# A change to a kernel

A Trainium2 kernel in Tile for eight cores. Each change is traced through the code before it is run; then its result is given, and at the end why.

## The inputs

From the reference program:

~~~python
kernel_name = 'mk_sandwich_d1_jaxref_r8_2f93e9'
_drawn_inputs = setup_float32
def setup_float32(seed: int=0):
    np.random.seed(seed)
    _w = jnp.asarray
    def _L0_attn_setup():
        import math
        import jax, jax.numpy as jnp
        import numpy as np
        N_HEAD = 16
        key = jax.random.key(0)
        k1, k2, k3, k4 = jax.random.split(key, 4)
        B, T, C, R = (4, 256, 128, 64)
        std = 0.02
        return {'hidden_states': jax.random.normal(k1, (B, T, C), dtype=jnp.float32), 'W_basis': jax.random.normal(k2, (R, C), dtype=jnp.float32) * std, 'W_v': jax.random.normal(k3, (C, C), dtype=jnp.float32) * std, 'b_v': jnp.zeros((C,), dtype=jnp.float32), 'W_o': jax.random.normal(k4, (C, C), dtype=jnp.float32) * std, 'b_o': jnp.zeros((C,), dtype=jnp.float32)}
    _L0_attn_in = _L0_attn_setup()
    def _L0_ffn_setup():
        import jax, jax.numpy as jnp
        import numpy as np
        D_IN, D_HID = (128, 512)
        def _ternary(key, shape):
            return jax.random.randint(key, shape, -1, 2).astype(jnp.float32)
        def _tlin(x, w, s):
            return jnp.einsum('bsi,oi->bso', x, w) * s
        key = jax.random.key(0)
        ks = jax.random.split(key, 12)
        inv = lambda fan: 1.0 / np.sqrt(fan).astype(np.float32)
        return {'x': jax.random.normal(ks[0], (4, 256, D_IN), dtype=jnp.float32), 'w1_w': _ternary(ks[1], (D_HID, D_IN)), 'w1_s': jax.random.uniform(ks[2], (D_HID,), dtype=jnp.float32) * inv(D_IN), 'w2_w': _ternary(ks[3], (D_HID, D_IN)), 'w2_s': jax.random.uniform(ks[4], (D_HID,), dtype=jnp.float32) * inv(D_IN), 'h1_w': _ternary(ks[5], (D_HID, D_HID)), 'h1_s': jax.random.uniform(ks[6], (D_HID,), dtype=jnp.float32) * inv(D_HID), 'h2_w': _ternary(ks[7], (D_HID, D_HID)), 'h2_s': jax.random.uniform(ks[8], (D_HID,), dtype=jnp.float32) * inv(D_HID), 'w3_w': _ternary(ks[9], (D_IN, D_HID)), 'w3_s': jax.random.uniform(ks[10], (D_IN,), dtype=jnp.float32) * inv(D_HID)}
    _L0_ffn_in = _L0_ffn_setup()
    _d = {'L0_attn_hidden_states': _L0_attn_in['hidden_states'], 'L0_attn_W_basis': _L0_attn_in['W_basis'], 'L0_attn_W_v': _L0_attn_in['W_v'], 'L0_attn_b_v': _L0_attn_in['b_v'], 'L0_attn_W_o': _L0_attn_in['W_o'], 'L0_attn_b_o': _L0_attn_in['b_o'], 'L0_ffn_w1_w': _L0_ffn_in['w1_w'], 'L0_ffn_w1_s': _L0_ffn_in['w1_s'], 'L0_ffn_w2_w': _L0_ffn_in['w2_w'], 'L0_ffn_w2_s': _L0_ffn_in['w2_s'], 'L0_ffn_h1_w': _L0_ffn_in['h1_w'], 'L0_ffn_h1_s': _L0_ffn_in['h1_s'], 'L0_ffn_h2_w': _L0_ffn_in['h2_w'], 'L0_ffn_h2_s': _L0_ffn_in['h2_s'], 'L0_ffn_w3_w': _L0_ffn_in['w3_w'], 'L0_ffn_w3_s': _L0_ffn_in['w3_s']}
    _x0 = _d['L0_attn_hidden_states']
    _d['L0_attn_hidden_states'] = jax.random.normal(jax.random.fold_in(jax.random.key(0), 1), (8, 1024, 128), dtype=_x0.dtype)
    del _x0
    return _d
def setup_float32(seed=0):
    import zlib
    import numpy as np
    out = dict(_drawn_inputs(seed))
    spreads = {'L0_attn_b_v': (0.0, 0.1), 'L0_attn_b_o': (0.0, 0.1)}
    factors = {}
    for name, (base, spread) in spreads.items():
        noise = np.random.default_rng([zlib.crc32(name.encode()), seed]).standard_normal(out[name].shape)
        drawn = base * np.exp(spread * noise) if base else spread * noise
        out[name] = jnp.asarray(drawn.astype(out[name].dtype))
    for name, factor in factors.items():
        out[name] = (out[name] * factor).astype(out[name].dtype)
    return out
def setup_inputs():
    return {k: jnp.asarray(v).astype(jnp.bfloat16) for k, v in setup_float32(0).items()}
~~~

## The kernel

This version passes the check below.

~~~python
import math
from contextlib import ExitStack
import concourse.bass as bass
import concourse.tile as tile
from concourse import mybir
from concourse.libnrt import PhysicalAddress, get_dma_mask_from_physical, logical_to_physical_core_id
BF = mybir.dt.bfloat16
F32 = mybir.dt.float32
I32 = mybir.dt.int32
ACT = mybir.ActivationFunctionType
ALU = mybir.AluOpType
AX = mybir.AxisListType
ENG = mybir.EngineType
EPS = 1e-5
NEG = -1e30
SAFE_SUM = 1e7
PIECES = [(0, 4), (4, 6), (6, 7), (7, 8)]
def input_shard_spec():
    rank = ("core_a", "core_b", "hbm")
    spec = {"L0_attn_hidden_states": (rank, None, None)}
    for nm in ("h1", "h2"):
        spec[f"L0_ffn_{nm}_w"] = (rank[1:], rank[0])
        spec[f"L0_ffn_{nm}_s"] = (rank[1:],)
    for nm in ("w1", "w2"):
        spec[f"L0_ffn_{nm}_w"] = (rank[1:], None)
        spec[f"L0_ffn_{nm}_s"] = (rank[1:],)
    return spec
def kernel(tc, ins, outs):
    nc = tc.nc
    x = ins["L0_attn_hidden_states"]
    out = outs[0]
    w = {k[3:]: v for k, v in ins.items()}
    with ExitStack() as es:
        const = es.enter_context(tc.tile_pool(name="const", bufs=1))
        work = es.enter_context(tc.tile_pool(name="work", bufs=4))
        small = es.enter_context(tc.tile_pool(name="small", bufs=8))
        psp = es.enter_context(tc.tile_pool(name="psp", bufs=8, space=bass.MemoryType.PSUM))
        dram = es.enter_context(tc.tile_pool(name="dram", bufs=1, space=bass.MemoryType.DRAM))
        es.enter_context(tc.manual_schedule(engines={ENG.PE, ENG.Activation, ENG.DVE, ENG.Pool, ENG.SP}))
        def bank(nm, shape, dt=F32):
            return psp.tile(shape, dt, name=nm, tag="ps")
        x_sb = const.tile([128, 8, 128], BF, name="x_sb")
        xv = x[0].rearrange("(t p) c -> p t c", p=128)
        wb = const.tile([64, 128], BF, name="wb")
        wo = const.tile([128, 128], BF, name="wo")
        wv = const.tile([128, 128], BF, name="wv")
        hn = const.tile([128, 2, 256], BF, name="hn")
        wn = const.tile([128, 2, 128], BF, name="wn")
        w3n = const.tile([128, 512], BF, name="w3n")
        scl = const.tile([128, 4], BF, name="scl")
        vec = {}
        def load_vec(nm, eng=nc.sync):
            vb = const.tile([128, 1], BF, name="vb_" + nm)
            eng.dma_start(out=vb[:], in_=w[nm][:].rearrange("(p t) -> p t", t=1))
            vec[nm] = vb
        nc.sync.dma_start(out=x_sb[:, 0:2, :], in_=xv[:, 0:2, :])
        nc.scalar.dma_start(out=wv[:], in_=w["attn_W_v"][:, :])
        nc.sync.dma_start(out=x_sb[:, 2:4, :], in_=xv[:, 2:4, :])
        nc.scalar.dma_start(out=wo[:], in_=w["attn_W_o"][:, :])
        nc.scalar.preload_act_table_set("natural_log_exp_and_others")
        load_vec("attn_b_v", nc.scalar)
        load_vec("attn_b_o", nc.scalar)
        nc.sync.dma_start(out=wb[:], in_=w["attn_W_basis"][:, :])
        nc.sync.dma_start(out=x_sb[:, 4:8, :], in_=xv[:, 4:8, :])
        for i, nm in enumerate(("ffn_h1", "ffn_h2", "ffn_w1", "ffn_w2")):
            nc.sync.dma_start(out=scl[:, i:i + 1], in_=w[nm + "_s"][:].rearrange("(p t) -> p t", t=1))
        for i, nm in enumerate(("ffn_h1", "ffn_h2", "ffn_w1", "ffn_w2")):
            nc.sync.dma_start(out=hn[:, i, :] if i < 2 else wn[:, i - 2, :], in_=w[nm + "_w"][:, :])
        load_vec("ffn_w3_s")
        nc.sync.dma_start(out=w3n[:], in_=w["ffn_w3_w"][:, :])
        mine = const.tile([128, 640], BF, name="mine")
        wall = const.tile([128, 8, 640], BF, name="wall")
        half = nc.scalar.partition_id() // 4
        recvs = [dram.tile([8, (b - a) * 128, 128], BF, name=f"recv{a}") for a, b in PIECES]
        cc = es.enter_context(tc.collective(replica_groups=[list(range(8))], shared_outs=[wall[:]] + [r[:] for r in recvs], sems=1 + len(PIECES)))
        warm = const.tile([128, 512], BF, name="warm")
        nc.vector.memset(warm[:], 0.0)
        ones = const.tile([128, 128], BF, name="ones")
        nc.vector.memset(ones[:], 1.0)
        neg = const.tile([128, 128], BF, name="neg")
        nc.vector.memset(neg[:], -1.0 / 128)
        epst = const.tile([128, 1], F32, name="epst")
        nc.vector.memset(epst[:], EPS)
        mhalf = const.tile([128, 2], F32, name="mhalf")
        nc.vector.memset(mhalf[:], -0.5)
        onef = const.tile([128, 1], F32, name="onef")
        nc.vector.memset(onef[:], 1.0)
        ident = const.tile([128, 128], BF, name="ident")
        nc.gpsimd.affine_select(out=ident[:], in_=ones[:], pattern=[[-1, 128]], compare_op=ALU.is_equal,
                                fill=0.0, base=0, channel_multiplier=1)
        cent = const.tile([128, 128], BF, name="cent")
        nc.gpsimd.affine_select(out=cent[:], in_=neg[:], pattern=[[-1, 128]], compare_op=ALU.not_equal,
                                fill=1.0 - 1.0 / 128, base=0, channel_multiplier=1)
        va = const.tile([128, 8, 130], BF, name="va")
        nc.gpsimd.memset(va[:, :, 128:129], 1.0)
        wps = bank("warmps", [128, 512])
        def keep_warm(n, cols=512):
            for _ in range(n):
                nc.tensor.matmul(wps[:, 0:cols], lhsT=warm[:, 0:128], rhs=warm[:, 0:cols], start=True, stop=True)
        keep_warm(5)
        xT = const.tile([128, 1024], BF, name="xT")
        LT = const.tile([64, 1024], BF, name="LT")
        mv0 = const.tile([128, 8, 2], F32, name="mv0")
        rs0 = const.tile([128, 8], F32, name="rs0")
        lvw = const.tile([128, 192], BF, name="lvw")
        dg = const.tile([128, 8, 128], BF, name="dg")
        def x_stats(t0, t1):
            sts = []
            for t in range(t0, t1):
                st = small.tile([128, 6], F32, name="st0")
                nc.vector.bn_stats(out=st[:], in_=x_sb[:, t, :])
                sts.append(st)
            for t in range(t0, t1):
                nc.vector.bn_aggr(out=mv0[:, t, :], in_=sts[t - t0][:])
        def x_rstd(c):
            d = rs0[:, c * 4:c * 4 + 4]
            nc.scalar.activation(out=d, in_=mv0[:, c * 4:c * 4 + 4, 1], func=ACT.Ln, bias=epst[:])
            nc.scalar.activation(out=d, in_=d, func=ACT.Exp, scale=-0.5)
        def x_diag(c):
            for t in range(c * 4, c * 4 + 4):
                nc.vector.tensor_scalar(out=dg[:, t, :], in0=ident[:], scalar1=rs0[:, t:t + 1], scalar2=None, op0=ALU.mult)
        def x_cols(t0, t1):
            ps = bank("xps", [128, 512])
            n = (t1 - t0) * 128
            for u, t in enumerate(range(t0, t1)):
                nc.tensor.matmul(ps[:, u * 128:(u + 1) * 128], lhsT=x_sb[:, t, :], rhs=dg[:, t, :], start=True, stop=True)
            nc.scalar.copy(xT[:, t0 * 128:t1 * 128], ps[:, 0:n])
        def latent(t0, t1):
            ps = bank("lps", [64, 512])
            n = (t1 - t0) * 128
            nc.tensor.matmul(ps[:, 0:n], lhsT=lvw[:, 0:64], rhs=xT[:, t0 * 128:t1 * 128], start=True, stop=True)
            nc.scalar.copy(LT[:, t0 * 128:t1 * 128], ps[:, 0:n])
        vps = [None, None]
        def values_mm(c):
            vps[c] = bank("vps", [128, 4, 128])
            for u in range(4):
                t = c * 4 + u
                nc.tensor.matmul(vps[c][:, u, :], lhsT=xT[:, t * 128:(t + 1) * 128], rhs=lvw[:, 64:192], start=True, stop=True)
        x_stats(0, 4)
        junk = const.tile([128, 128], BF, name="junk")
        nm = const.tile([128, 1], F32, name="negm")
        nc.scalar.activation(out=junk[:], in_=wv[:], func=ACT.Copy, scale=-1.0 / 128, accum_out=nm[:])
        wvc = const.tile([128, 128], BF, name="wvc")
        nc.scalar.activation(out=wvc[:], in_=wv[:], func=ACT.Identity, bias=nm[:])
        x_rstd(0)
        aps = bank("aps", [128, 512])
        wbps = bank("wbps", [128, 512])
        woT = const.tile([128, 128], BF, name="woT")
        wbT = const.tile([128, 64], BF, name="wbT")
        nc.tensor.matmul(wbps[:, 0:64], lhsT=wb[:], rhs=ident[0:64, 0:64], start=True, stop=True)
        nc.tensor.matmul(aps[:, 0:128], lhsT=wo[:], rhs=cent[:], start=True, stop=True)
        nc.vector.tensor_copy(wbT[:], wbps[:, 0:64])
        nc.scalar.copy(woT[:], aps[:, 0:128])
        nc.tensor.matmul(wbps[:, 64:128], lhsT=cent[:], rhs=wbT[:], start=True, stop=True)
        nc.vector.tensor_copy(lvw[:, 0:64], wbps[:, 64:128])
        x_diag(0)
        nc.tensor.matmul(aps[:, 128:256], lhsT=wvc[:], rhs=woT[:], start=True, stop=True)
        nc.scalar.copy(lvw[:, 64:192], aps[:, 128:256])
        keep_warm(1, 128)
        bias = const.tile([128, 128], F32, name="bias")
        def bias_row():
            nc.tensor.matmul(aps[:, 256:384], lhsT=vec["attn_b_v"][:].to_broadcast([128, 128]), rhs=woT[:], start=True, stop=False)
            nc.tensor.matmul(aps[:, 256:384], lhsT=vec["attn_b_o"][:].to_broadcast([128, 128]), rhs=cent[:], start=False, stop=True)
            nc.vector.tensor_copy(bias[:], aps[:, 256:384])
        def values(c):
            q = slice(c * 4, c * 4 + 4)
            nc.vector.tensor_tensor(out=va[:, q, 0:128], in0=vps[c][:], in1=bias[:].unsqueeze(1).to_broadcast([128, 4, 128]), op=ALU.add)
        dsc = const.tile([128, 4, 128], BF, name="dsc")
        dw3 = const.tile([128, 128], BF, name="dw3")
        w3T = const.tile([128, 4, 128], BF, name="w3T")
        act, dve = nc.scalar.copy, nc.vector.tensor_copy
        def scale_diag():
            nc.gpsimd.tensor_tensor(out=dsc[:], in0=ident[:].unsqueeze(1).to_broadcast([128, 4, 128]),
                                    in1=scl[:].unsqueeze(2).to_broadcast([128, 4, 128]), op=ALU.mult)
        def share_weights():
            ps = bank("wt", [128, 512])
            for i in range(2):
                for k in range(2):
                    nc.tensor.matmul(ps[:, (i * 2 + k) * 128:(i * 2 + k + 1) * 128], lhsT=hn[:, i, k * 128:(k + 1) * 128], rhs=dsc[:, i, :],
                                     start=True, stop=True)
            pw = bank("wtw", [128, 256])
            for i in range(2):
                nc.tensor.matmul(pw[:, i * 128:(i + 1) * 128], lhsT=wn[:, i, :], rhs=dsc[:, 2 + i, :], start=True, stop=True)
            nc.scalar.copy(mine[:, 0:512], ps[:])
            nc.scalar.copy(mine[:, 512:640], pw[:, bass.ds(half * 128, 128)])
            cc.remote_dma_broadcast_einops(wall[:], mine[:], remote_sem=cc.sems[0], repeat="R p f -> S p R f")
            cc.wait_inc(cc.sems[0], 16, acquire=[wall[:]])
        def hcols(layer, k, o):
            a = layer * 256 + (k % 2) * 128
            return wall[:, (k // 2) * 4 + o, a:a + 128]
        H1, H2 = 0, 1
        def prep_w3(e):
            ps = bank("w3p", [128, 4, 128])
            for i in range(4):
                nc.tensor.matmul(ps[:, i, :], lhsT=w3n[:, i * 128:(i + 1) * 128], rhs=dw3[:], start=True, stop=True)
            e(w3T[:], ps[:])
        pT = const.tile([128, 36 * 128], BF, name="pT")
        GROUPS = [[(0, 0, 1), (1, 0, 2)], [(2, 0, 3)], [(3, 0, 4)], [(4, 0, 4)], [(5, 0, 4)], [(4, 4, 5), (5, 4, 6)],
                  [(6, 0, 4)], [(7, 0, 4)], [(6, 4, 7)], [(7, 4, 8)]]
        pos = {}
        for grp in GROUPS:
            for j, i0, i1 in grp:
                for i in range(i0, i1):
                    pos[j, i] = len(pos) * 128
        def pblk(j, i, n=1):
            return pT[:, pos[j, i]:pos[j, i] + n * 128]
        xr = const.tile([128, 8, 128], BF, name="xr")
        xc = const.tile([128, 8, 128], BF, name="xc")
        xrc = const.tile([128, 8, 128], BF, name="xrc")
        xh = const.tile([128, 8, 128], BF, name="xh")
        xT2 = const.tile([128, 1024], BF, name="xT2")
        sall = const.tile([128, 8], F32, name="sall")
        hh = [const.tile([128, 4, 512], BF, name=f"hh{c}") for c in range(2)]
        ys = [None] * 4
        def lcol(t0, t1):
            return LT[:, t0 * 128:t1 * 128]
        def scores(gi):
            sk = bank("sk", [128, 512])
            n = 0
            for j, i0, i1 in GROUPS[gi]:
                for i in range(i0, i1):
                    nc.tensor.matmul(sk[:, n:n + 128], lhsT=lcol(i, i + 1), rhs=lcol(j, j + 1), start=True, stop=True)
                    n += 128
            j, i0, _ = GROUPS[gi][0]
            nc.scalar.activation(out=pblk(j, i0, n // 128), in_=sk[:, 0:n], func=ACT.Exp, scale=0.125)
        def masks(gi):
            for j, i0, i1 in GROUPS[gi]:
                if i1 == j + 1:
                    nc.gpsimd.affine_select(out=pblk(j, j), in_=pblk(j, j), pattern=[[1, 128]], compare_op=ALU.is_ge, fill=0.0, base=0,
                                            channel_multiplier=-1)
        def safe_scores(j, mq, mk):
            m2 = small.tile([128, 2], F32, name="m2")
            nb = (j + 4) // 4
            for b in range(nb):
                i0, i1 = b * 4, min(j + 1, b * 4 + 4)
                sq = bank("sq", [128, 512])
                n = (i1 - i0) * 128
                nc.tensor.matmul(sq[:, 0:n], lhsT=lcol(j, j + 1), rhs=lcol(i0, i1), start=True, stop=i1 <= j)
                if i1 == j + 1:
                    nc.tensor.matmul(sq[:, n - 128:n], lhsT=ident[:], rhs=mq[:], start=False, stop=True)
                nc.vector.tensor_reduce(out=m2[:, b:b + 1], in_=sq[:, 0:n], axis=AX.X, op=ALU.max, negate=True)
            if nb == 2:
                nc.vector.tensor_tensor(out=m2[:, 0:1], in0=m2[:, 0:1], in1=m2[:, 1:2], op=ALU.min)
            dm = work.tile([128, 128], BF, name="dm")
            nc.vector.tensor_scalar(out=dm[:], in0=ident[:], scalar1=m2[:, 0:1], scalar2=None, op0=ALU.mult)
            for b in range(nb):
                i0, i1 = b * 4, min(j + 1, b * 4 + 4)
                sk = bank("sks", [128, 512])
                n = (i1 - i0) * 128
                for i in range(i0, i1):
                    sl = sk[:, (i - i0) * 128:(i - i0 + 1) * 128]
                    nc.tensor.matmul(sl, lhsT=lcol(i, i + 1), rhs=lcol(j, j + 1), start=True, stop=False)
                    nc.tensor.matmul(sl, lhsT=ones[:], rhs=dm[:], start=False, stop=i != j)
                    if i == j:
                        nc.tensor.matmul(sl, lhsT=ident[:], rhs=mk[:], start=False, stop=True)
                nc.scalar.activation(out=pblk(j, i0, i1 - i0), in_=sk[:, 0:n], func=ACT.Exp, scale=0.125)
        def attend(pr):
            if ys[pr] is None:
                ys[pr] = bank("y", [128, 2, 129])
            for u in range(2):
                j = pr * 2 + u
                for i in range(j + 1):
                    nc.tensor.matmul(ys[pr][:, u, :], lhsT=pblk(j, i), rhs=va[:, i, 0:129], start=i == 0, stop=i == j)
        def sums(pr):
            nc.vector.tensor_copy(sall[:, pr * 2:pr * 2 + 2], ys[pr][:, :, 128])
        rsl = [None] * 4
        def pool_rstd(dst, var, eng=None):
            if eng:
                ve = small.tile([128, 2], F32, name="ve")[:, 0:var.shape[-1]]
                eng.tensor_scalar(out=ve, in0=var, scalar1=EPS, scalar2=None, op0=ALU.add)
                var = ve
            nc.gpsimd.tensor_tensor(out=dst, in0=var, in1=mhalf[:, 0:var.shape[-1]], op=ALU.pow)
        def mean_square(dst, src):
            sq = work.tile([128, 128], BF, name="sq")
            nc.scalar.activation(out=sq[:], in_=src, func=ACT.Square, scale=1.0 / math.sqrt(128.0), accum_out=dst)
        def norm1(pr):
            mv = small.tile([128, 2, 2], F32, name="mv1")
            s = sall[:, pr * 2:pr * 2 + 2]
            s2 = small.tile([128, 2], F32, name="s2")
            sts = []
            for u in range(2):
                st = small.tile([128, 6], F32, name="st1")
                nc.vector.bn_stats(out=st[:], in_=ys[pr][:, u, 0:128])
                sts.append(st)
            nc.vector.scalar_tensor_tensor(out=s2[:], in0=s, scalar=EPS, in1=s, op0=ALU.mult, op1=ALU.mult)
            for u in range(2):
                nc.vector.bn_aggr(out=mv[:, u, :], in_=sts[u][:])
            nc.vector.tensor_tensor(out=s2[:], in0=s2[:], in1=mv[:, :, 1], op=ALU.add)
            rsl[pr] = small.tile([128, 2], F32, name="rs1")
            pool_rstd(rsl[pr][:], s2[:])
        def norm2(pr, by_act):
            var = small.tile([128, 2, 2], F32, name="mv2")
            for u in range(2):
                t = pr * 2 + u
                nc.vector.scalar_tensor_tensor(out=xrc[:, t, :], in0=ys[pr][:, u, 0:128], scalar=rsl[pr][:, u:u + 1], in1=xc[:, t, :],
                                               op0=ALU.mult, op1=ALU.add)
                if by_act:
                    mean_square(var[:, u, 1:2], xrc[:, t, :])
            if not by_act:
                sts = []
                for u in range(2):
                    st = small.tile([128, 6], F32, name="st2")
                    nc.vector.bn_stats(out=st[:], in_=xrc[:, pr * 2 + u, :])
                    sts.append(st)
                for u in range(2):
                    nc.vector.bn_aggr(out=var[:, u, :], in_=sts[u][:])
            rsl[pr] = small.tile([128, 2], F32, name="rs2")
            pool_rstd(rsl[pr][:], var[:, :, 1], nc.gpsimd if by_act else nc.vector)
        def normed_rows(pr, eng):
            for u in range(2):
                t = pr * 2 + u
                if eng == "dve":
                    nc.vector.tensor_scalar(out=xh[:, t, :], in0=xrc[:, t, :], scalar1=rsl[pr][:, u:u + 1], scalar2=None, op0=ALU.mult)
                else:
                    nc.gpsimd.tensor_tensor(out=xh[:, t, :], in0=xrc[:, t, :], in1=rsl[pr][:, u:u + 1].to_broadcast([128, 128]), op=ALU.mult)
        def normed_cols(pr, eng):
            tp = bank("tp", [128, 256], BF)
            for u in range(2):
                nc.tensor.transpose(tp[:, u * 128:(u + 1) * 128], xh[:, pr * 2 + u, :], ident[:])
            eng(xT2[:, pr * 256:(pr + 1) * 256], tp[:])
        def mu_of(c):
            return mv0[:, c * 4:c * 4 + 4, 0].unsqueeze(2).to_broadcast([128, 4, 128])
        def residual_rows(c):
            q = slice(c * 4, c * 4 + 4)
            nc.gpsimd.tensor_tensor(out=xr[:, q, :], in0=xrc[:, q, :], in1=mu_of(c), op=ALU.add)
        def centred_rows(c):
            q = slice(c * 4, c * 4 + 4)
            nc.gpsimd.tensor_tensor(out=xc[:, q, :], in0=x_sb[:, q, :], in1=mu_of(c), op=ALU.subtract)
        def glu(c):
            cols = slice(c * 512, (c + 1) * 512)
            for o in range(4):
                p1 = bank("p1", [128, 512])
                nc.tensor.matmul(p1[:], lhsT=wall[:, o, 512:640], rhs=xT2[:, cols], start=True, stop=True)
                g = work.tile([128, 512], BF, name="g")
                nc.scalar.activation(out=g[:], in_=p1[:], func=ACT.Silu)
                p2 = bank("p2", [128, 512])
                nc.tensor.matmul(p2[:], lhsT=wall[:, 4 + o, 512:640], rhs=xT2[:, cols], start=True, stop=True)
                nc.vector.tensor_tensor(out=hh[c][:, o, :], in0=p2[:], in1=g[:], op=ALU.mult)
        x_cols(0, 2)
        x_cols(2, 4)
        latent(0, 2)
        latent(2, 4)
        x_stats(4, 8)
        bias_row()
        scores(0)
        x_rstd(1)
        masks(0)
        values_mm(0)
        values(0)
        x_diag(1)
        scores(1)
        scores(2)
        x_cols(4, 8)
        latent(4, 8)
        centred_rows(0)
        masks(1)
        masks(2)
        scale_diag()
        values_mm(1)
        attend(0)
        sums(0)
        norm1(0)
        share_weights()
        scores(3)
        attend(1)
        sums(1)
        norm1(1)
        values(1)
        scores(4)
        scores(5)
        masks(5)
        scores(6)
        norm2(0, False)
        scores(7)
        scores(8)
        masks(8)
        scores(9)
        masks(9)
        norm2(1, False)
        nc.scalar.preload_act_table_set("silu_and_others")
        centred_rows(1)
        attend(2)
        normed_rows(0, "dve")
        sums(2)
        normed_cols(0, dve)
        attend(3)
        normed_rows(1, "dve")
        sums(3)
        normed_cols(1, dve)
        residual_rows(0)
        nc.gpsimd.tensor_tensor(out=dw3[:], in0=cent[:], in1=vec["ffn_w3_s"][:].to_broadcast([128, 128]), op=ALU.mult)
        norm1(2)
        norm1(3)
        o_sb = const.tile([128, 8, 128], BF, name="o_sb")
        a1 = [const.tile([128, 4, 512], BF, name=f"a1{c}") for c in range(2)]
        a2 = [const.tile([128, 4, 512], BF, name=f"a2{c}") for c in range(2)]
        def hidden_mm(src, wT, o, c0, n):
            p = bank("p", [128, 512])
            for k in range(4):
                nc.tensor.matmul(p[:, 0:n], lhsT=hcols(wT, k, o), rhs=src[:, k, c0:c0 + n], start=k == 0, stop=k == 3)
            return p
        def hidden_act(p, dst, o, c0, n):
            nc.scalar.activation(out=dst[:, o, c0:c0 + n], in_=p[:, 0:n], func=ACT.Gelu)
        def hidden(src, wT, dst, c0, n):
            for o in range(4):
                hidden_act(hidden_mm(src, wT, o, c0, n), dst, o, c0, n)
        xr2 = const.tile([128, 6, 128], BF, name="xr2")
        def regroup(t0, t1):
            rows = dram.tile([(t1 - t0) * 128, 128], BF, name=f"rows{t0}")
            nc.sync.dma_start(out=rows[:, :].rearrange("(t p) c -> p t c", p=128), in_=xr[:, t0:t1, :])
            nc.sync.dma_start(out=xr2[:, t0:t1, :], in_=rows[:, :].rearrange("(p u) c -> p u c", p=128))
        def project(t0, t1, piece):
            z = bank("z", [128, 2, 128])
            p0, p1 = piece
            n = p1 - p0
            c = p0 // 4
            a = (p0 % 4) * 128
            for i, t in enumerate(range(t0, t1)):
                for k in range(4):
                    nc.tensor.matmul(z[:, i, :], lhsT=a2[c][:, k, a:a + n * 128][:, t - p0::n], rhs=w3T[:, k, :], start=k == 0, stop=k == 3)
            return z, t0, t1, small.tile([128, 2], F32, name="rs3")
        def stats3(*zs):
            for z, t0, t1, rs in zs:
                n = t1 - t0
                mv = small.tile([128, 2, 2], F32, name="mv3")
                sts = []
                for i in range(n):
                    st = small.tile([128, 6], F32, name="st3")
                    nc.vector.bn_stats(out=st[:], in_=z[:, i, :])
                    sts.append(st)
                for i in range(n):
                    nc.vector.bn_aggr(out=mv[:, i, :], in_=sts[i][:])
                pool_rstd(rs[:, 0:n], mv[:, 0:n, 1], nc.vector)
        def rows3(zr):
            z, t0, t1, rs = zr
            for i, t in enumerate(range(t0, t1)):
                nc.vector.scalar_tensor_tensor(out=o_sb[:, t, :], in0=z[:, i, :], scalar=rs[:, i:i + 1], in1=(xr2 if t < 6 else xr)[:, t, :], op0=ALU.mult, op1=ALU.add)
        def masks_to_root():
            tot = 0
            root = logical_to_physical_core_id(0, 0)
            for r in range(1, 8):
                tot += bin(get_dma_mask_from_physical(logical_to_physical_core_id(r, 0), root)).count("1")
            return tot
        arrivals = masks_to_root()
        def send(pi):
            t0, t1 = PIECES[pi]
            recv = recvs[pi]
            ptc = lambda a: a.rearrange("(p u) c -> p u c", p=128)
            for arm in tc.SwitchCoreId([ENG.Pool, ENG.SP], n=128):
                rank = arm.logical % 8
                if rank:
                    phys = logical_to_physical_core_id(arm.logical - rank, 0)
                    pa = PhysicalAddress.from_phys(phys)
                    cc.remote_dma(ptc(recv[rank]), o_sb[:, t0:t1, :], remote_sem=cc.sems[1 + pi], pid=pa.pnc, routing_id=pa.rid,
                                  dma_engine_mask=get_dma_mask_from_physical(arm.pa.phys, phys))
                else:
                    nc.sync.dma_start(out=ptc(out[0][t0 * 128:t1 * 128, :]), in_=o_sb[:, t0:t1, :])
                    if pi == 0:
                        cc.wait_entry_barrier(synchronizes=[r[:] for r in recvs])
                    cc.wait_inc(cc.sems[1 + pi], arrivals, acquire=[recv[:]])
                    blocks = lambda a: a.rearrange("r (b q) c -> r b (q c)", q=16)
                    nc.sync.dma_start(out=blocks(out[1:8, t0 * 128:t1 * 128, :]), in_=blocks(recv[1:8, :, :]))
        cps = bank("cps", [1, 8])
        ok = const.tile([1, 8], F32, name="ok")
        okm = const.tile([1, 1], I32, name="okm")
        def check_sums():
            nc.tensor.matmul(cps[:], lhsT=onef[:], rhs=sall[:], start=True, stop=True)
            nc.vector.tensor_scalar(out=ok[:], in0=cps[:], scalar1=SAFE_SUM, scalar2=None, op0=ALU.is_le)
            nc.vector.tensor_reduce(out=okm[:], in_=ok[:], axis=AX.X, op=ALU.min)
        check_sums()
        glu(0)
        norm2(2, True)
        norm2(3, True)
        normed_rows(2, "dve")
        normed_rows(3, "dve")
        prep_w3(act)
        hidden(hh[0], H1, a1[0], 0, 512)
        normed_cols(2, dve)
        normed_cols(3, dve)
        glu(1)
        residual_rows(1)
        hidden(a1[0], H2, a2[0], 0, 512)
        flag = nc.values_load(okm[0:1, 0:1], engines=[ENG.PE, ENG.Activation, ENG.DVE, ENG.Pool, ENG.SP], min_val=0, max_val=1)
        with tc.If(flag == 0):
            mq = const.tile([128, 128], BF, name="mq")
            nc.gpsimd.memset(mq[:], 0.0)
            mk = const.tile([128, 128], BF, name="mk")
            nc.gpsimd.affine_select(out=mk[:], in_=mq[:], pattern=[[1, 128]], compare_op=ALU.is_ge,
                                    fill=NEG, base=0, channel_multiplier=-1)
            nc.gpsimd.affine_select(out=mq[:], in_=mq[:], pattern=[[-1, 128]], compare_op=ALU.is_ge,
                                    fill=NEG, base=0, channel_multiplier=1)
            nc.scalar.preload_act_table_set("natural_log_exp_and_others")
            for pr in range(4):
                for u in range(2):
                    safe_scores(pr * 2 + u, mq, mk)
                ys[pr] = None
                attend(pr)
                sums(pr)
                norm1(pr)
                norm2(pr, False)
                normed_rows(pr, "dve")
                normed_cols(pr, dve)
            for c in range(2):
                residual_rows(c)
                glu(c)
            hidden(hh[0], H1, a1[0], 0, 512)
            hidden(a1[0], H2, a2[0], 0, 512)
            nc.scalar.preload_act_table_set("gelu_and_others")
        regroup(0, 4)
        regroup(4, 6)
        hidden(hh[1], H1, a1[1], 0, 256)
        zs = project(0, 2, (0, 4)), project(2, 4, (0, 4))
        stats3(*zs)
        hidden(a1[1], H2, a2[1], 0, 256)
        rows3(zs[0])
        rows3(zs[1])
        send(0)
        hidden(hh[1], H1, a1[1], 256, 256)
        z4 = project(4, 6, (4, 6))
        stats3(z4)
        hidden(a1[1], H2, a2[1], 256, 128)
        rows3(z4)
        send(1)
        hidden(a1[1], H2, a2[1], 384, 128)
        z6 = project(6, 7, (6, 7))
        stats3(z6)
        z7 = project(7, 8, (7, 8))
        stats3(z7)
        rows3(z6)
        send(2)
        rows3(z7)
        send(3)
~~~

## The check

Each version is built for the chip and then run in the instruction-level simulator with its race detector on. The run must end, and the outputs must be finite and agree with the reference within bounds. A version can fail by a data race, a semaphore race, a deadlock, NaN or inf, wrong values, a read of memory that it has not written, or a refusal by the build. The simulator fills memory that was never written with NaN and refuses most reads of bytes that still belong to an earlier tile. Tile gives a tile its slot at its first write; tiles of one tag take their slots in the order in which the code first writes them, while other ready work may be reordered; a deadlock over slots is found when the kernel is built.

## Change 1, to the kernel above

~~~diff
--- before.py
+++ after.py
@@ -13,7 +13,7 @@
 ENG = mybir.EngineType
 EPS = 1e-5
 NEG = -1e30
-SAFE_SUM = 1e7
+BASIS_SAFE = 4.0
 PIECES = [(0, 4), (4, 6), (6, 7), (7, 8)]
 def input_shard_spec():
     rank = ("core_a", "core_b", "hbm")
@@ -49,19 +49,19 @@
         w3n = const.tile([128, 512], BF, name="w3n")
         scl = const.tile([128, 4], BF, name="scl")
         vec = {}
-        def load_vec(nm, eng=nc.sync):
+        def load_vec(nm):
             vb = const.tile([128, 1], BF, name="vb_" + nm)
-            eng.dma_start(out=vb[:], in_=w[nm][:].rearrange("(p t) -> p t", t=1))
+            nc.sync.dma_start(out=vb[:], in_=w[nm][:].rearrange("(p t) -> p t", t=1))
             vec[nm] = vb
+        nc.scalar.preload_act_table_set("natural_log_exp_and_others")
         nc.sync.dma_start(out=x_sb[:, 0:2, :], in_=xv[:, 0:2, :])
-        nc.scalar.dma_start(out=wv[:], in_=w["attn_W_v"][:, :])
         nc.sync.dma_start(out=x_sb[:, 2:4, :], in_=xv[:, 2:4, :])
-        nc.scalar.dma_start(out=wo[:], in_=w["attn_W_o"][:, :])
-        nc.scalar.preload_act_table_set("natural_log_exp_and_others")
-        load_vec("attn_b_v", nc.scalar)
-        load_vec("attn_b_o", nc.scalar)
         nc.sync.dma_start(out=wb[:], in_=w["attn_W_basis"][:, :])
+        nc.sync.dma_start(out=wv[:], in_=w["attn_W_v"][:, :])
+        nc.sync.dma_start(out=wo[:], in_=w["attn_W_o"][:, :])
         nc.sync.dma_start(out=x_sb[:, 4:8, :], in_=xv[:, 4:8, :])
+        load_vec("attn_b_v")
+        load_vec("attn_b_o")
         for i, nm in enumerate(("ffn_h1", "ffn_h2", "ffn_w1", "ffn_w2")):
             nc.sync.dma_start(out=scl[:, i:i + 1], in_=w[nm + "_s"][:].rearrange("(p t) -> p t", t=1))
         for i, nm in enumerate(("ffn_h1", "ffn_h2", "ffn_w1", "ffn_w2")):
@@ -97,7 +97,7 @@
         def keep_warm(n, cols=512):
             for _ in range(n):
                 nc.tensor.matmul(wps[:, 0:cols], lhsT=warm[:, 0:128], rhs=warm[:, 0:cols], start=True, stop=True)
-        keep_warm(5)
+        keep_warm(6)
         xT = const.tile([128, 1024], BF, name="xT")
         LT = const.tile([64, 1024], BF, name="LT")
         mv0 = const.tile([128, 8, 2], F32, name="mv0")
@@ -112,12 +112,12 @@
                 sts.append(st)
             for t in range(t0, t1):
                 nc.vector.bn_aggr(out=mv0[:, t, :], in_=sts[t - t0][:])
-        def x_rstd(c):
-            d = rs0[:, c * 4:c * 4 + 4]
-            nc.scalar.activation(out=d, in_=mv0[:, c * 4:c * 4 + 4, 1], func=ACT.Ln, bias=epst[:])
+        def x_rstd(t0, t1):
+            d = rs0[:, t0:t1]
+            nc.scalar.activation(out=d, in_=mv0[:, t0:t1, 1], func=ACT.Ln, bias=epst[:])
             nc.scalar.activation(out=d, in_=d, func=ACT.Exp, scale=-0.5)
-        def x_diag(c):
-            for t in range(c * 4, c * 4 + 4):
+        def x_diag(t0, t1):
+            for t in range(t0, t1):
                 nc.vector.tensor_scalar(out=dg[:, t, :], in0=ident[:], scalar1=rs0[:, t:t + 1], scalar2=None, op0=ALU.mult)
         def x_cols(t0, t1):
             ps = bank("xps", [128, 512])
@@ -136,27 +136,37 @@
             for u in range(4):
                 t = c * 4 + u
                 nc.tensor.matmul(vps[c][:, u, :], lhsT=xT[:, t * 128:(t + 1) * 128], rhs=lvw[:, 64:192], start=True, stop=True)
-        x_stats(0, 4)
-        junk = const.tile([128, 128], BF, name="junk")
-        nm = const.tile([128, 1], F32, name="negm")
-        nc.scalar.activation(out=junk[:], in_=wv[:], func=ACT.Copy, scale=-1.0 / 128, accum_out=nm[:])
-        wvc = const.tile([128, 128], BF, name="wvc")
-        nc.scalar.activation(out=wvc[:], in_=wv[:], func=ACT.Identity, bias=nm[:])
-        x_rstd(0)
         aps = bank("aps", [128, 512])
         wbps = bank("wbps", [128, 512])
         woT = const.tile([128, 128], BF, name="woT")
         wbT = const.tile([128, 64], BF, name="wbT")
+        junk = const.tile([128, 128], BF, name="junk")
+        nm = const.tile([128, 1], F32, name="negm")
+        wvc = const.tile([128, 128], BF, name="wvc")
+        gram = const.tile([64, 1], F32, name="gram")
+        okm = const.tile([1, 1], I32, name="okm")
+        x_stats(0, 2)
+        x_rstd(0, 2)
         nc.tensor.matmul(wbps[:, 0:64], lhsT=wb[:], rhs=ident[0:64, 0:64], start=True, stop=True)
+        x_stats(2, 4)
+        nc.scalar.activation(out=junk[:], in_=wv[:], func=ACT.Copy, scale=-1.0 / 128, accum_out=nm[:])
+        nc.vector.tensor_copy(wbT[:], wbps[:, 0:64])
+        x_rstd(2, 4)
+        x_diag(0, 2)
+        keep_warm(1, 256)
+        nc.tensor.matmul(wbps[:, 64:128], lhsT=cent[:], rhs=wbT[:], start=True, stop=True)
+        x_cols(0, 2)
+        nc.vector.tensor_copy(lvw[:, 0:64], wbps[:, 64:128])
+        x_diag(2, 4)
+        nc.scalar.activation(out=wvc[:], in_=wv[:], func=ACT.Identity, bias=nm[:])
         nc.tensor.matmul(aps[:, 0:128], lhsT=wo[:], rhs=cent[:], start=True, stop=True)
-        nc.vector.tensor_copy(wbT[:], wbps[:, 0:64])
+        latent(0, 2)
+        x_cols(2, 4)
+        nc.tensor.matmul(wbps[0:64, 128:192], lhsT=lvw[:, 0:64], rhs=lvw[:, 0:64], start=True, stop=True)
         nc.scalar.copy(woT[:], aps[:, 0:128])
-        nc.tensor.matmul(wbps[:, 64:128], lhsT=cent[:], rhs=wbT[:], start=True, stop=True)
-        nc.vector.tensor_copy(lvw[:, 0:64], wbps[:, 64:128])
-        x_diag(0)
+        latent(2, 4)
         nc.tensor.matmul(aps[:, 128:256], lhsT=wvc[:], rhs=woT[:], start=True, stop=True)
         nc.scalar.copy(lvw[:, 64:192], aps[:, 128:256])
-        keep_warm(1, 128)
         bias = const.tile([128, 128], F32, name="bias")
         def bias_row():
             nc.tensor.matmul(aps[:, 256:384], lhsT=vec["attn_b_v"][:].to_broadcast([128, 128]), rhs=woT[:], start=True, stop=False)
@@ -336,61 +346,81 @@
                 p2 = bank("p2", [128, 512])
                 nc.tensor.matmul(p2[:], lhsT=wall[:, 4 + o, 512:640], rhs=xT2[:, cols], start=True, stop=True)
                 nc.vector.tensor_tensor(out=hh[c][:, o, :], in0=p2[:], in1=g[:], op=ALU.mult)
-        x_cols(0, 2)
-        x_cols(2, 4)
-        latent(0, 2)
-        latent(2, 4)
+        def check_basis():
+            nc.scalar.activation(out=junk[0:64, 0:64], in_=wbps[0:64, 128:192], func=ACT.Square, accum_out=gram[:])
+            nc.tensor.matmul(wbps[0:1, 192:193], lhsT=gram[:], rhs=onef[0:64, :], start=True, stop=True)
+            nc.vector.tensor_scalar(out=okm[:], in0=wbps[0:1, 192:193], scalar1=BASIS_SAFE, scalar2=None, op0=ALU.is_le)
+        scores(0)
+        masks(0)
         x_stats(4, 8)
         bias_row()
-        scores(0)
-        x_rstd(1)
-        masks(0)
         values_mm(0)
+        x_rstd(4, 8)
         values(0)
-        x_diag(1)
+        x_diag(4, 8)
         scores(1)
+        masks(1)
         scores(2)
+        masks(2)
         x_cols(4, 8)
+        centred_rows(0)
+        keep_warm(1, 256)
+        check_basis()
         latent(4, 8)
-        centred_rows(0)
-        masks(1)
-        masks(2)
-        scale_diag()
-        values_mm(1)
         attend(0)
         sums(0)
         norm1(0)
-        share_weights()
-        scores(3)
+        scale_diag()
         attend(1)
         sums(1)
         norm1(1)
-        values(1)
+        values_mm(1)
+        scores(3)
+        share_weights()
+        norm2(0, False)
         scores(4)
         scores(5)
         masks(5)
+        values(1)
         scores(6)
-        norm2(0, False)
+        flag = nc.values_load(okm[0:1, 0:1], engines=[ENG.PE, ENG.Activation, ENG.DVE, ENG.Pool, ENG.SP], min_val=0, max_val=1)
         scores(7)
+        norm2(1, False)
         scores(8)
         masks(8)
         scores(9)
         masks(9)
-        norm2(1, False)
-        nc.scalar.preload_act_table_set("silu_and_others")
-        centred_rows(1)
         attend(2)
         normed_rows(0, "dve")
+        attend(3)
+        with tc.If(flag == 0):
+            mq = const.tile([128, 128], BF, name="mq")
+            nc.gpsimd.memset(mq[:], 0.0)
+            mk = const.tile([128, 128], BF, name="mk")
+            nc.gpsimd.affine_select(out=mk[:], in_=mq[:], pattern=[[1, 128]], compare_op=ALU.is_ge,
+                                    fill=NEG, base=0, channel_multiplier=-1)
+            nc.gpsimd.affine_select(out=mq[:], in_=mq[:], pattern=[[-1, 128]], compare_op=ALU.is_ge,
+                                    fill=NEG, base=0, channel_multiplier=1)
+            for pr in range(4):
+                for u in range(2):
+                    safe_scores(pr * 2 + u, mq, mk)
+                attend(pr)
+            for pr in range(2):
+                sums(pr)
+                norm1(pr)
+                norm2(pr, False)
+            normed_rows(0, "dve")
+        nc.scalar.preload_act_table_set("silu_and_others")
+        normed_cols(0, dve)
+        normed_rows(1, "dve")
+        normed_cols(1, dve)
         sums(2)
-        normed_cols(0, dve)
-        attend(3)
-        normed_rows(1, "dve")
         sums(3)
-        normed_cols(1, dve)
-        residual_rows(0)
+        centred_rows(1)
         nc.gpsimd.tensor_tensor(out=dw3[:], in0=cent[:], in1=vec["ffn_w3_s"][:].to_broadcast([128, 128]), op=ALU.mult)
         norm1(2)
         norm1(3)
+        residual_rows(0)
         o_sb = const.tile([128, 8, 128], BF, name="o_sb")
         a1 = [const.tile([128, 4, 512], BF, name=f"a1{c}") for c in range(2)]
         a2 = [const.tile([128, 4, 512], BF, name=f"a2{c}") for c in range(2)]
@@ -460,14 +490,7 @@
                     cc.wait_inc(cc.sems[1 + pi], arrivals, acquire=[recv[:]])
                     blocks = lambda a: a.rearrange("r (b q) c -> r b (q c)", q=16)
                     nc.sync.dma_start(out=blocks(out[1:8, t0 * 128:t1 * 128, :]), in_=blocks(recv[1:8, :, :]))
-        cps = bank("cps", [1, 8])
-        ok = const.tile([1, 8], F32, name="ok")
-        okm = const.tile([1, 1], I32, name="okm")
-        def check_sums():
-            nc.tensor.matmul(cps[:], lhsT=onef[:], rhs=sall[:], start=True, stop=True)
-            nc.vector.tensor_scalar(out=ok[:], in0=cps[:], scalar1=SAFE_SUM, scalar2=None, op0=ALU.is_le)
-            nc.vector.tensor_reduce(out=okm[:], in_=ok[:], axis=AX.X, op=ALU.min)
-        check_sums()
+        regroup(0, 4)
         glu(0)
         norm2(2, True)
         norm2(3, True)
@@ -480,33 +503,6 @@
         glu(1)
         residual_rows(1)
         hidden(a1[0], H2, a2[0], 0, 512)
-        flag = nc.values_load(okm[0:1, 0:1], engines=[ENG.PE, ENG.Activation, ENG.DVE, ENG.Pool, ENG.SP], min_val=0, max_val=1)
-        with tc.If(flag == 0):
-            mq = const.tile([128, 128], BF, name="mq")
-            nc.gpsimd.memset(mq[:], 0.0)
-            mk = const.tile([128, 128], BF, name="mk")
-            nc.gpsimd.affine_select(out=mk[:], in_=mq[:], pattern=[[1, 128]], compare_op=ALU.is_ge,
-                                    fill=NEG, base=0, channel_multiplier=-1)
-            nc.gpsimd.affine_select(out=mq[:], in_=mq[:], pattern=[[-1, 128]], compare_op=ALU.is_ge,
-                                    fill=NEG, base=0, channel_multiplier=1)
-            nc.scalar.preload_act_table_set("natural_log_exp_and_others")
-            for pr in range(4):
-                for u in range(2):
-                    safe_scores(pr * 2 + u, mq, mk)
-                ys[pr] = None
-                attend(pr)
-                sums(pr)
-                norm1(pr)
-                norm2(pr, False)
-                normed_rows(pr, "dve")
-                normed_cols(pr, dve)
-            for c in range(2):
-                residual_rows(c)
-                glu(c)
-            hidden(hh[0], H1, a1[0], 0, 512)
-            hidden(a1[0], H2, a2[0], 0, 512)
-            nc.scalar.preload_act_table_set("gelu_and_others")
-        regroup(0, 4)
         regroup(4, 6)
         hidden(hh[1], H1, a1[1], 0, 256)
         zs = project(0, 2, (0, 4)), project(2, 4, (0, 4))
~~~

### Trace

1. The hunks, in the diff's order.
 - `SAFE_SUM` becomes `BASIS_SAFE = 4.0`.
 - The loads of `wv`, `wo`, `attn_b_v` and `attn_b_o` move to `nc.sync`; the table preload moves ahead of them.
 - `keep_warm(5)` becomes 6, writing bank `wps`.
 - `x_rstd` and `x_diag` take tile ranges, touching `rs0` and `dg`.
 - The opening is reordered: `wbps[0:64, 128:192]` gains a Gram matmul, and `gram` [64,1] and `okm` are declared early.
 - `check_basis` replaces `check_sums`, using `junk`, `gram`, `wbps[0:1, 192:193]` and `okm`.
 - The schedule is reordered. `values_load` and the `If` move up before the Silu preload; the If body shrinks and no longer sets `ys[pr] = None`.
 - `regroup(0, 4)` moves before `glu(0)`; the old check and old If go.

2. Loads. Each moved tile is still written by one DMA, and Tile makes its readers wait. `wv` is first read by the Copy activation into `junk`, `wo` by the matmul with `cent`; both come later in the code. Only the issuing queue and the order of the loads changed, so nothing is left unwritten here.

3. Ranges. `x_rstd(0, 2)` reads `mv0[:, 0:2, 1]`, written by `x_stats(0, 2)`. `x_rstd(2, 4)` follows `x_stats(2, 4)`, and `x_rstd(4, 8)` follows `x_stats(4, 8)`. `x_diag` follows each. `x_cols(0, 2)` needs `dg` 0 and 1, written by `x_diag(0, 2)`; `x_cols(2, 4)` and `x_cols(4, 8)` likewise. `latent(0, 2)` needs `lvw[:, 0:64]`, copied from `wbps` above it. Coverage of 0..7 is complete.

4. The Gram matmul. lhsT and rhs are `lvw[:, 0:64]`, [128,64] bf16, giving [64,64] on partitions 0–63. Does its start flag harm other columns of `wbps`? The Trainium skill's PSUM page says such a matmul clears bits over the bank's written quadrants, not data, and no group in `wbps` is open, each being start and stop at once. Columns 64:128 were copied out before in any case.

5. `check_basis`. ACT Square reads `wbps[0:64, 128:192]` and accumulates fp32 into `gram`. PE then takes `gram` [64,1] and `onef[0:64, :]` [64,1], both fp32 on partitions 0–63, into one element. `onef` was memset at the start. DVE compares that single PSUM input and writes int32 to SBUF. Operands are legal, and the readers are ordered by tile dependencies.

6. Value of the flag. `W_basis` has std 0.02 over 128 columns. A Gram diagonal is about 128 × 0.0004 = 0.051, squared 0.0026, times 64 gives 0.17. An off-diagonal entry has variance about 128 × 1.6e-7 = 2.0e-5, times 4032 gives 0.083. The sum is about 0.25, under 4.0, so `okm` is 1 and `with tc.If(flag == 0)` skips its body at run time.

7. PSUM slots: 8 banks, tag "ps". Early on, `wps`, `aps` and `wbps` are held while `xps`, `lps`, `sk` and `vps` come and go. `aps` is freed by the DVE copy to `bias`, which precedes `values(0)` on DVE; `vps[0]` is freed there. `wps` ends with the last `keep_warm(1, 256)` and `wbps` with `check_basis`. ACT drains `sk`, `xps` and `lps` in the order PE fills them. Later y0..y3 are held, because the If rewrites them: four banks. That leaves four for `sk`, `wt`, `wtw`, `vps[1]`, and inside the If for `sq` and `sks`. Each of these is drained by an instruction standing ahead of the next need. No cycle over slots appears.

8. Attention order. `attend(1)` needs j = 2, 3: groups 1 and 2, masked by `masks(1)` and `masks(2)`, and `va` rows 0–3 from `values(0)`. `attend(2)` needs groups 3, 4, 5 with `masks(5)`, and `va` up to row 5 from `values(1)`. `attend(3)` needs groups 6 to 9, both masked. `norm2(0, False)` reads `xc` 0 and 1 from `centred_rows(0)`. `norm2(2, True)` reads `xc` 4, 5 from `centred_rows(1)`, still earlier. `regroup(0, 4)` reads `xr` after `residual_rows(0)`. All are written first.

9. The moved If and Python state. `rsl` is a Python list, rebound by each call while the code is traced, whatever the run-time branch does. Which tile does each later reader name?
 - Before the If: `norm2(0, False)` binds `rsl[0]` to tile A, and `norm2(1, False)` binds `rsl[1]` to tile B. Both are written unconditionally.
 - `normed_rows(0, "dve")` before the If reads A.
 - In the If, trip pr = 0: `norm1(0)` binds `rsl[0]` to a new rs1 tile, then `norm2(0, False)` runs `rsl[pr] = small.tile([128, 2], F32, name="rs2")`, tile C. The If's `normed_rows(0, "dve")` reads C inside.
 - Trip pr = 1: `norm1(1)` and `norm2(1, False)` bind `rsl[1]` to tile D. Its only write is `pool_rstd(rsl[pr][:], var[:, :, 1], ...)` inside the If.
 - After the If, unconditionally: `normed_rows(1, "dve")` runs `scalar1=rsl[pr][:, u:u + 1]` with pr = 1. That is D, not B.

10. Following it. With flag 1 the pow that writes D never executes, so the DVE multiply for t = 2 and t = 3 takes its scalar from D's slot. B, which holds the right values, has no reader at all. If D has a fresh slot, its bytes were never written and hold the NaN fill. If D took a slot freed by A or B, the bytes still belong to that earlier tile, whose owner changes only by the skipped write. Both are a read of memory the run has not given to D. Tile sees a write before the read in the trace, so the build need not object.

11. Other state rebound in the If. `rsl[0]` has no reader after the If. `rsl[2]` and `rsl[3]` are not bound there. `ys[pr]` keeps its unconditional tile, since `ys[pr] = None` is gone and `attend` reuses it. `xrc`, `sall`, `pT` and `xh` are fixed const tiles with earlier unconditional writes. Only `rsl[1]` escapes.

12. Weighing. The read of D occurs on every schedule with these inputs, since the flag is 1. Nothing found earlier stops the build. The forecast is a read of never-written or foreign bytes at `normed_rows(1, "dve")`; should the simulator merely carry the NaN fill through, the same fault would show as NaN in `xh` rows 2 and 3.

Verdict before the run: it reads memory that it has not written, or goes out of bounds (chance of passing: 4 in 100).

### Result

The version read memory that it had not written, or went out of bounds.

~~~text
concourse.bass_interp.WorkerFailure: Worker process crashed during simulation: 3 (exit code 1), 4 (exit code 1), 6 (exit code 1), 7 (exit code 1)
Worker 3 raised RuntimeError: Attempt to read data for sbuf tensor rs2_754 (id: 118) accessed memory that's uninitialized
(The other workers' errors are in this exception's `raised`, and on stderr.)
~~~

## Trying a fix

Steps 9 and 10 found it: `rs2_754` in worker 3's message is an `rs2` tile, evidently D, read by `normed_rows(1, "dve")` after the skipped If. That call must run before the If with B, and again inside it with D.

~~~diff
--- before.py
+++ after.py
@@ -394,4 +394,5 @@
         normed_rows(0, "dve")
         attend(3)
+        normed_rows(1, "dve")
         with tc.If(flag == 0):
             mq = const.tile([128, 128], BF, name="mq")
@@ -411,7 +412,7 @@
                 norm2(pr, False)
             normed_rows(0, "dve")
+            normed_rows(1, "dve")
         nc.scalar.preload_act_table_set("silu_and_others")
         normed_cols(0, dve)
-        normed_rows(1, "dve")
         normed_cols(1, dve)
         sums(2)
~~~

B now feeds `xh` rows 2 and 3 on the common path, and D is read only where it is written. `xh` is a const tile, so both paths leave it valid for `normed_cols(1, dve)`. The patch adds no tile and no PSUM bank, and `norm2(1, False)` already precedes the moved call. Later `rsl[2]` and `rsl[3]` bindings are unconditional. What remains is a fault past the stopping point, such as a race, that the crash hid. Chance of passing: 90 in 100.

The patched version passed the check.

The pass confirms that the moved call cures the unwritten read with the flag at 1; the patched version was not run on a chip, and the flag 0 body was not run. It drops no tile and keeps the early `If`, but the multiply for t = 2 and 3 leaves its place behind the block. "That call must run before the If" is too strong: having the `If` write B's tile would also do.

## Why change 1 failed

The rule that decides the case comes from the code: `rsl` is a Python list, and tracing rebinds `rsl[1]` inside the `If` whatever the branch does at run time. A reader traced afterwards therefore names the tile of the skipped body.

In the kernel before the change, the `If` body ran `normed_rows` and `normed_cols` itself, and nothing after it read `rsl`. A chip would be harmed too: row tiles t = 2 and 3 would be scaled by leftover SBUF bytes.

The trace in hindsight. Steps 9 and 10 decided it and hold. The message settles step 10's alternative: the bytes were uninitialized, not another tile's. That fits the count: at most four `rs2` tiles are traced up to that read, against `bufs=8`. It also shows that the build accepted the code, and it supports step 6's flag of 1 on worker 3, the only one whose error is printed. Step 7's claim of no slot cycle is supported by the builds of the failing and the patched version; it was not traced trip by trip. The flag 0 path was not run.

To carry over. When a change moves a conditional block so that code after it still reads results, check every Python name rebound to a new tile inside the block: an unconditional reader afterwards must name a tile also written when the branch is skipped.
